# A change to a kernel

A Trainium2 kernel in raw Bass. Each change is traced through the code before it is run; then its result is given, and at the end why.

## The inputs

From the reference program:

~~~python
kernel_name = 'mk_hybrid_d1_jaxref_r8_8713a9'
~~~

The reference program's inputs, by name, type and shape:

~~~text
L0_attn_a_x: float32 [8, 256, 128]
L0_attn_a_Wq: float32 [128, 128]
L0_attn_a_bq: float32 [128]
L0_attn_a_Wk: float32 [128, 128]
L0_attn_a_bk: float32 [128]
L0_attn_a_Wv: float32 [128, 128]
L0_attn_a_bv: float32 [128]
L0_attn_a_Wo: float32 [128, 128]
L0_attn_a_bo: float32 [128]
L0_attn_b_W_K: float32 [16, 64, 128]
L0_attn_b_W_Q: float32 [16, 64, 128]
L0_attn_b_W_V: float32 [16, 64, 128]
L0_attn_b_W_O: float32 [128, 1024]
L0_ffn_centroids: float32 [8, 128]
L0_ffn_ln_g: float32 [8, 128]
L0_ffn_ln_b: float32 [8, 128]
L0_ffn_w1: float32 [8, 512, 128]
L0_ffn_b1: float32 [8, 512]
L0_ffn_w2: float32 [8, 128, 512]
L0_ffn_b2: float32 [8, 128]
~~~

## The kernel

This version passes the check below. Parts that the changes do not touch are left out, as marked.

~~~python
from contextlib import ExitStack
import concourse.bass as bass
from concourse import mybir
F32 = mybir.dt.float32
BF16 = mybir.dt.bfloat16
I32 = mybir.dt.int32
ALU = mybir.AluOpType
ACT = mybir.ActivationFunctionType
AX = mybir.AxisListType
P = 128
NB = 8
L = 256
T = L // P
NT = NB * T
D = 128
EPS = 1e-5
HA = 16
# ... lines 18 to 20 left out
NU = NT // 4
UL = 4 * P
W_A = P + L
SLOTS = 10
CHUNK = 2 * NB * P
PRODS = 3
PAIRED = (((0, 0), (2, 0), (4, 0), (6, 0)), ((1, 0), (3, 0), (5, 0), (7, 0), (0, 1)))
# ... lines 28 to 32 left out
NPAIR = HB // 2
STEPS = NPAIR // 2
# ... lines 35 to 37 left out
NE = 8
F = 512
FC = F // P
NTOK = NB * L
NSLOT = (NTOK + NE * (P - 1)) // P
NDYN = NSLOT - NE
JMAX = NTOK // P - 1
GT = 4
NG = NT // GT
ROW = 2 * D + 2
WP = F + FC + 2
XR, WR, YR = 8, 4, 4
XS_AT = WR * WP + XR * ROW + 2 * F
SKIP = 4096.0
C_ID, C_BEFORE, C_CAUSAL, C_FIRST, C_UPTO = 0, 128, 256, 384, 392
C_SLOT = C_UPTO + NE * NE
C_NEXT = C_SLOT + NDYN
C_FULL = C_NEXT + NDYN
C_TOKEN = C_FULL + JMAX
C_PART = C_TOKEN + NT
C_REGION = C_PART + 1
C_COLS = C_REGION + GT * NE
# ... lines 60 to 80 left out
    to = np.zeros((P, 2, 2 * HA), np.float32)
# ... lines 82 to 87 left out
def view(tile, offset, dims, rows=P):
    step = tile[:].ap[0][0]
    return bass.AP(tile, offset, [[step, rows]] + [list(d) for d in dims])
class Own:
    def __init__(self, eng, sem, per):
        self.eng, self.sem, self.per, self.n = eng, sem, per, 0
# ... lines 94 to 96 left out
    def after(self, ins):
        self.n += 1
        assert self.n <= self.per
        ins.then_inc(self.sem, 1)
        self.eng.wait_ge(self.sem, self.base + self.n)
def need(eng, sem, n):
    if not isinstance(n, int) or n > 0:
        eng.wait_ge(sem, n)
def hybrid_layer(nc, x_in, w_a, wo_a, b_a, bo_a, w_b, wo_b, cent, w1, w2, b2, sel_in, const, out):
    ctx = ExitStack()
    with ctx:
        def sb(name, shape, dt=F32):
            return ctx.enter_context(nc.sbuf_tensor(name, shape, dt))
# ... lines 110 to 113 left out
        ps = ctx.enter_context(nc.psum_tensor("ps", [P, 8 * 512], F32))
        wide = ps
        bank = [ps[:, (5 + i) * 512:(6 + i) * 512] for i in range(3)]
        cst = sb("cst", [P, C_COLS])
        ident = cst[:, C_ID:C_ID + P]
        xres = sb("xres", [P, NT * D])
# ... lines 120 to 124 left out
        stat = sb("stat", [P, NT * 6])
        mv = sb("mv", [P, NT * 2])
# ... lines 127 to 141 left out
        cent_s = sb("cent_s", [P, NE])
# ... lines 143 to 145 left out
        b2s = sb("b2s", [P, NE * D])
        before = sb("before", [P, P], BF16)
# ... lines 148 to 153 stand in the diff
        var2 = sb("var2", [P, NT])
        both = sb("both", [P, NT])
        root2 = sb("root2", [P, NT])
        plus = sb("plus", [P, NT])
        shift = sb("shift", [P, NT])
        pack = sb("pack", [P, NT * ROW])
        vTt = sb("vTt", [P, GT * P])
        amax = sb("amax", [P, NT])
        arg = sb("arg", [P, NT])
        ea = sb("ea", [P, NT])
        pick = sb("pick", [P, NT * NE])
        pick2 = sb("pick2", [P, NT * NE])
        pmax = sb("pmax", [P, NT])
        onehot = sb("onehot", [P, NT * NE], BF16)
        hsum = sb("hsum", [P, NG * NE], BF16)
        row_f = sb("row_f", [P, NT])
        row = sb("row", [P, NT], I32)
        over = sb("over", [P, NE * JMAX])
        total_s = sb("total_s", [P, NE])
        extra = sb("extra", [P, NE])
        upto = sb("upto", [P, NE * NE])
        end = sb("end", [P, NE])
        past = sb("past", [P, NDYN * NE])
        owner_f = sb("owner_f", [P, NDYN])
        own_w2 = sb("own_w2", [P, NDYN], I32)
        own_wp = sb("own_wp", [P, NDYN], I32)
        step_r = sb("step_r", [P, NE])
        step_v = sb("step_v", [P, NE])
        past2 = sb("past2", [P, NDYN * NE])
        first_f = sb("first_f", [P, NDYN])
        first_r = sb("first_r", [P, NDYN], I32)
        past3 = sb("past3", [P, NDYN * NE])
        valid = sb("valid", [P, NDYN])
        skip = sb("skip", [P, NSLOT])
# ... lines 188 to 193 left out
        x_dram = nc.dram_tensor("after_ffn", (NTOK, D), F32, kind="Internal").ap()
# ... lines 195 to 209 left out
        in_f, in_b, in_r, filled, in_back = sems("", "in_f in_b in_r filled in_back")
# ... lines 211 to 214 left out
        f_ld, f_wl = [sem(f"f_ld{i}") for i in range(XR)], [sem(f"f_wl{i}") for i in range(WR)]
# ... lines 216 to 218 left out
        own_ln, own_sm, own_sum, own_f = sems("own_", "ln sm sum f")
# ... lines 220 to 224 left out
        def landed(k, s, ring, total=NSLOT):
            return 16 * (k * ((total - 1 - s % ring) // ring + 1) + s // ring)
        def wait_all(eng, sem_list, k, total):
            for i, sm in enumerate(sem_list):
                eng.wait_ge(sm, landed(k + 1, i, len(sem_list), total))
        def w1_of(s):
# ... lines 231 to 237 stand in the diff
            return (b + j // STEPS, j % STEPS)
        def nth(n):
# ... lines 240 to 253 stand in the diff
            return (n[1] % 2 * 2 + x) * 2 * T
        def some(b):
            return not isinstance(b, int) or 0 <= b < NB
# ... lines 257 to 324 left out
        def _(pool):
# ... lines 326 to 336 left out
            def add_up(r):
# ... lines 338 to 345 left out
                nc.gpsimd.tensor_tensor(view(sum2, r % RP * 4 * P, [[2 * P, 2], [1, 2 * P]]),
                                        view(sum4, 0, [[4 * P, 2], [1, 2 * P]]),
                                        view(sum4, 2 * P, [[4 * P, 2], [1, 2 * P]]), ALU.add).then_inc(a_sum, 1)
            for r in range(NR):
                add_up(r)
            def powers(k, g):
                pool.wait_ge(f_ve, k * NG + g + 1)
# ... lines 353 to 365 stand in the diff
            def give_back(k, s, place):
                q = s % YR
                pool.wait_ge(f_ys, k * NSLOT + s + 1)
# ... lines 369 to 386 stand in the diff
                                        view(mhalf, 0, [[4, T], [1, 4]]), ALU.pow).then_inc(n_rs, 1)
            def divide(b, j):
                n = (b, j)
                for x in range(2):
                    pool.wait_ge(b_r, 2 * nth(n) + x + 1)
                    for t in range(T):
                        px = view(pb, p_at(n, x, 0, t), [[BLOCKS * P, 2], [1, (t + 1) * P]])
# ... lines 394 to 401 stand in the diff
                act.wait_ge(a_xT, u + 1)
                need(act, a_proj, 3 * (u - 1))
                nc.scalar.copy(xnT[:, u % 2 * UL:(u % 2 + 1) * UL], bank[0]).then_inc(a_xTs, 1)
            def projected(u, i):
# ... lines 406 to 410 left out
                nc.scalar.activation(dst, view(wide, (6, 7, 4)[i] * 512, [[P, 4], [1, P]]), ACT.Identity,
                                     bias=ba[:, i:i + 1]).then_inc(a_qkv, 1)
# ... lines 413 to 427 left out
            nc.scalar.copy(causal[:], cst[:, C_CAUSAL:C_CAUSAL + P]).then_inc(in_r, 1)
# ... lines 429 to 431 left out
            for u in range(NU):
                projected(u, 0)
                projected(u, 1)
                if u + 1 < NU:
                    turned(u + 1)
                projected(u, 2)
# ... lines 438 to 468 stand in the diff
                    act.wait_ge(f_tx, m + 1)
                    need(act, f_h, m - 1)
                    if s >= NE:
                        act.wait_ge(f_wl[(s - NE) % WR], landed(k, s - NE, WR, NDYN) + 16)
                    nc.scalar.activation(xsT[s % 2][:], turned_ps[s % 2][:, 0:P], ACT.Identity,
                                         bias=tile[:, c + F + FC + 1:c + F + FC + 2],
                                         scale=tile[:, c + F + FC:c + F + FC + 1]).then_inc(f_xs, 1)
                def hidden(s):
# ... lines 477 to 479 left out
                    need(act, f_y, m - 1)
                    for c in (0, 1):
                        last = nc.scalar.activation(hT[s % 2][:, c * P:(c + 1) * P],
# ... lines 483 to 496 stand in the diff
                for hh in range(2):
                    for t in range(T):
                        o, m = p_at(n, x, hh, t), m_at(n, x) + t * 2 + hh
                        c = (2 * x + hh) * 512 + t * P
                        last = nc.scalar.activation(pb[:, o:o + (t + 1) * P], wide[:, c:c + (t + 1) * P], ACT.Exp,
                                                    bias=nmax[:, m:m + 1], accum_out=psum[:, m:m + 1])
                last.then_inc(b_e, 1)
            def copy_p(n, x, hh):
                act.wait_ge(b_t, 4 * nth(n) + 2 * x + 2 - hh)
                need(act, b_pv, nth(n))
                c = (2 * x + hh) * BLOCKS * P
                nc.scalar.copy(pT[:, c:c + BLOCKS * P], bank[hh][:, 0:BLOCKS * P]).then_inc(b_pa, 1)
            def step(b, j):
                n, n1 = (b, j), at(b, j + 1)
                if ok(n):
                    copy_p(n, 0, 1)
                    copy_p(n, 0, 0)
                if ok(n1):
                    exp_b(n1, 0)
                if ok(n):
# ... lines 517 to 523 stand in the diff
            def turn_xn(u):
                pe.wait_ge(a_xn, u + 1)
                need(pe, a_xTs, u)
# ... lines 527 to 609 left out
            pe.wait_ge(a_qkv, 3 * NU)
            for i in range(3 * NR):
                expand(i)
                if i >= 8 and i % 3 == 2:
                    out_a((i - 8) // 3)
                if i == 8:
# ... lines 616 to 671 stand in the diff
                    need(pe, f_xs, m - 1)
                    nc.tensor.transpose(turned_ps[s % 2][:, 0:P], xs[s % XR][:, 0:D],
                                        ident).then_inc(f_tx, 1)
# ... lines 675 to 698 left out
                for s in range(NSLOT):
# ... lines 700 to 702 left out
                    if s > 0:
                        if s - 1 == NE - 2:
                            pe.wait_ge(f_tab, k + 1)
# ... lines 706 to 711 stand in the diff
                need(pe, b_pa, 3 * STEPS * b - 6)
                for t in range(T):
                    last = nc.tensor.transpose(bank[1][:, t * P:(t + 1) * P], xn[:, t * D:(t + 1) * D], ident)
# ... lines 715 to 749 left out
            def mask_b(x):
                for hh in range(2):
                    last = nc.tensor.matmul(view(wide, (2 * x + hh) * 512, [[2 * P, 2], [1, P]]), id_bf[:],
                                            view(causal, 0, [[0, 2], [1, P]]), start=False, stop=True,
                                            skip_group_check=True)
                last.then_inc(b_s, 1)
            def turn_p(n, x):
                pe.wait_ge(b_n, 2 * nth(n) + x + 1)
                for hh in (1, 0):
                    if x == 1:
# ... lines 760 to 765 stand in the diff
                        need(pe, b_pd, nth(n))
                        if n[1] == 1:
                            need(pe, b_x, n[0])
                    for c in range(BLOCKS):
                        o = p_at(n, x, hh, c)
                        last = nc.tensor.transpose(bank[hh][:, c * P:(c + 1) * P], pb[:, o:o + P], ident)
                    last.then_inc(b_t, 1)
            def values_b(n):
                pe.wait_ge(b_pa, 3 * nth(n) + 3)
                pe.wait_ge(b_pd, nth(n) + 1)
                pe.wait_ge(b_v, least(nth(n) + 3, NB * STEPS))
# ... lines 777 to 786 left out
            def step(b, j):
                n, n1, n2 = (b, j), at(b, j + 1), at(b, j + 2)
                bv = b + j // 2
                if ok(n1):
                    scores_b(n1, 0)
                    scores_b(n1, 1)
                    mask_b(0)
                if ok(n):
                    turn_p(n, 0)
                if ok(n1):
                    mask_b(1)
                if ok(n2):
                    project_qk(n2, 0)
                if some(bv) and j != 1 or some(b) and j == 1:
                    project_v(n, bv, (j + 2) % STEPS)
                if ok(n):
# ... lines 803 to 808 stand in the diff
                    out_proj_b(n)
                if ok(n):
# ... lines 811 to 817 stand in the diff
            def xtile(b, t):
                return xres[:, bass.ds((t * NB + b) * D, D)]
            def statistics(tiles, cols, done):
# ... lines 821 to 826 left out
                lo = tiles[0]
# ... lines 828 to 935 left out
            residual_a(NU - 1)
            fo = Own(dve, own_f, 1000)
# ... lines 938 to 1059 stand in the diff
                    need(dve, f_st[q], landed(k, s, YR))
                    t = xs[s % XR]
                    b2e = b2s[:, s * D:(s + 1) * D] if s < NE else b2s[:, bass.ds(at_e[s - NE] // FC, D)]
# ... lines 1063 to 1075 left out
                def finish(s):
                    dve.wait_ge(f_y, k * NSLOT + s + 1)
                    t = xs[s % XR]
                    nc.vector.scalar_tensor_tensor(ys[s % YR][:], wide[:, s % 2 * 512:s % 2 * 512 + D],
                                                   t[:, 2 * D:2 * D + 1], t[:, D:2 * D], ALU.mult,
                                                   ALU.add).then_inc(f_ys, 1)
                for s in range(NSLOT):
                    if s == NE:
                        at_e = loaded(own_w2, mybir.EngineType.DVE, (NE - 1) * F)
                    before_y(s)
                    hidden(s)
# ... lines 1087 to 1092 stand in the diff
                                    ALU.mult).then_inc(b_w, 1)
            def norm_b(b):
# ... lines 1095 to 1134 left out
            def step(b, j):
                n, n1, n2 = (b, j), at(b, j + 1), at(b, j + 2)
                bv = b + j // 2
                if ok(at(b, j - 1)):
                    copy_z(at(b, j - 1))
                if ok(n):
                    invert(n, 1)
                if ok(n1):
                    max_b(n1, 0)
                    max_b(n1, 1)
                if ok(n2):
                    copy_qk(n2, 0)
                if some(bv) and j != 1 or some(b) and j == 1:
                    copy_v(n, (j + 2) % STEPS)
                if ok(n):
                    copy_p(n)
                if ok(n1):
                    invert(n1, 0)
                if j == 1 and some(b + 1):
                    copy_xT(b + 1)
                if ok(n2):
                    copy_qk(n2, 1)
                if j == 0 and some(b - 1):
# ... lines 1158 to 1163 stand in the diff
                statistics([t * NB + 4 * q + i for t in range(T) for i in range(4)], [[NB, T], [1, 4]], n_ve)
                if q == 0:
# ... lines 1166 to 1172 stand in the diff
    import concourse.bacc as bacc
    from concourse.bass_utils import run_bass_kernel_spmd as run
# ... lines 1175 to 1200 left out
~~~

## The check

Each version is built for the chip and then run in the instruction-level simulator with its race detector on. The run must end, and the outputs must be finite and agree with the reference within bounds. A version can fail by a data race, a semaphore race, a deadlock, NaN or inf, wrong values, a read of memory that it has not written, or a refusal by the build. The simulator fills memory that was never written with NaN and refuses most reads of bytes that still belong to an earlier tile.

## Change 1, to the kernel above

~~~diff
--- before.py
+++ after.py
@@ -148,6 +148,7 @@
         ones_bf = sb("ones_bf", [P, P], BF16)
         region = sb("region", [1, GT * NE], BF16)
         zero = sb("zero", [P, 8 * ROW])
+        fmv = sb("fmv", [P, NT * 2])
         vv = sb("vv", [P, 2 * NT])
         rr = sb("rr", [P, 2 * NT])
         rv = sb("rv", [P, NT])
@@ -231,7 +232,8 @@
             return (wps, s * WP) if s < NE else (wring[(s - NE) % WR], 0)
         jb = wide[:, 4 * 512:5 * 512]
         wb_ = [wide[:, i * 512:(i + 1) * 512] for i in range(5)]
-        aff_ps, rank_at, total_ps = (wb_[2], bank[1]), (7 * 512, 3 * 512), wb_[0]
+        aff_at, rank_at = [[n * 512 + 384 + g * GT * NE for g in range(NG)] for n in (2, 3)]
+        total_at = 3 * 512 + 256
         turned_ps = (bank[0], wb_[2])
         hid_act, hid_dve = (bank[1], wb_[3]), (bank[2], wb_[4])
         def at(b, j):
@@ -240,14 +242,13 @@
             return n[0] * STEPS + n[1]
         def ok(n):
             return not isinstance(n[0], int) or 0 <= n[0] < NB
-        def all_steps(eng, step, lead, tail):
-            for i in range(-lead, STEPS):
+        def all_steps(step, lead, tail):
+            for i in range(-lead, NB * STEPS + tail):
                 step(*at(0, i))
-            with eng.Fori(1, NB - 1) as b:
-                for j in range(STEPS):
-                    step(b, j)
-            for i in range(STEPS + tail):
-                step(*at(NB - 1, i))
+        def group_at(n):
+            return divmod(nth(n) - 2 * STEPS - 1, 2 * STEPS)
+        def place_of(k, p):
+            return p if k == 0 else p % GT // 2 * NB + p // GT * 2 + p % 2
         def p_at(n, x, hh, t):
             return ((n[1] % 2 * 2 + x) * 2 + hh) * BLOCKS * P + t * P
         def m_at(n, x):
@@ -353,13 +354,14 @@
                 c = 2 * g * GT
                 nc.gpsimd.tensor_tensor(rr[:, c:c + 2 * GT], vv[:, c:c + 2 * GT], mhalf[:, 0:2 * GT],
                                         ALU.pow).then_inc(f_rs, 1)
-            def dispatch(k, g):
+            def dispatch(k, g, tiles=range(GT)):
                 n = k * NG + g + 1
                 pool.wait_ge(f_row, n)
                 pool.wait_ge(f_vh, n)
                 pool.wait_ge(f_res, n)
                 pool.wait_ge(f_al, n)
-                for t in range(g * GT, (g + 1) * GT):
+                for i in tiles:
+                    t = g * GT + i
                     nc.gpsimd.indirect_dma_start(
                         out=xs_dram, out_offset=bass.IndirectOffsetOnAxis(ap=row[:, t:t + 1], axis=0),
                         in_=pack[:, t * ROW:(t + 1) * ROW], in_offset=None).then_inc(f_sent, 16)
@@ -369,18 +371,13 @@
                 nc.gpsimd.indirect_dma_start(
                     out=place, out_offset=bass.IndirectOffsetOnAxis(ap=dest[q][:, 0:1], axis=0),
                     in_=ys[q][:], in_offset=None, bounds_check=NTOK - 1, oob_is_err=False).then_inc(f_st[q], 16)
-            def ffn(k, place):
-                if k == 0:
-                    pool.wait_ge(filled, 16)
-                for i in range(XR):
-                    need(pool, f_ld[i], landed(k, i, XR))
-                for g in range(NG):
-                    powers(k, g)
-                for g in range(NG):
-                    dispatch(k, g)
-                for s in range(NSLOT):
-                    give_back(k, s, place)
-            ffn(0, x_dram)
+            pool.wait_ge(filled, 16)
+            for g in range(NG):
+                powers(0, g)
+            for g in range(NG):
+                dispatch(0, g)
+            for s in range(NSLOT):
+                give_back(0, s, x_dram)
             for q in range(2):
                 pool.wait_ge(n_ve, q + 1)
                 nc.gpsimd.tensor_tensor(view(rstd, 4 * q, [[NB, T], [1, 4]]), view(veps, 4 * q, [[NB, T], [1, 4]]),
@@ -394,8 +391,22 @@
                         last = nc.gpsimd.tensor_tensor(
                             px, px, view(prec, m_at(n, x) + t * 2, [[1, 2], [0, (t + 1) * P]]), ALU.mult)
                     last.then_inc(b_n, 1)
-            all_steps(pool, divide, 0, 0)
-            ffn(1, out.rearrange("b l d -> (b l) d"))
+            def step(b, j):
+                n = (b, j)
+                divide(b, j)
+                h, d = group_at(n)
+                if 0 <= h < NG - 1 and d == 2:
+                    powers(1, h)
+                if 1 <= h and d < GT:
+                    dispatch(1, h - 1, [d])
+            for i in range(XR):
+                pool.wait_ge(f_ld[i], landed(1, i, XR))
+            all_steps(step, 0, 0)
+            powers(1, NG - 1)
+            dispatch(1, NG - 2)
+            dispatch(1, NG - 1)
+            for s in range(NSLOT):
+                give_back(1, s, out.rearrange("b l d -> (b l) d"))
         @block.scalar
         def _(act):
             def turned(u):
@@ -438,31 +449,24 @@
             sum_values()
             for t in range(T):
                 exps_a(t)
+            def residual(k, g):
+                n = k * NG + g + 1
+                act.wait_ge(f_cf, n)
+                for t in range(g * GT, (g + 1) * GT):
+                    x = place_of(k, t) * D
+                    last = nc.scalar.activation(pack[:, t * ROW + D:t * ROW + 2 * D], xres[:, x:x + D],
+                                                ACT.Identity, bias=shift[:, t:t + 1], scale=plus[:, t:t + 1])
+                last.then_inc(f_res, 1)
+            def turned_v(k, g):
+                n = k * NG + g
+                act.wait_ge(f_vT, n + 1)
+                need(act, f_aff, n)
+                nc.scalar.copy(vTt[:], bank[k][:]).then_inc(f_vTs, 1)
+            def exps(k, g):
+                act.wait_ge(f_am, k * NG + g + 1)
+                nc.scalar.activation(ea[:, g * GT:(g + 1) * GT], arg[:, g * GT:(g + 1) * GT],
+                                     ACT.Exp).then_inc(f_ea, 1)
             def ffn(k):
-                def residual(g):
-                    n = k * NG + g + 1
-                    act.wait_ge(f_cf, n)
-                    for t in range(g * GT, (g + 1) * GT):
-                        last = nc.scalar.activation(pack[:, t * ROW + D:t * ROW + 2 * D], xres[:, t * D:(t + 1) * D],
-                                                    ACT.Identity, bias=shift[:, t:t + 1], scale=plus[:, t:t + 1])
-                    last.then_inc(f_res, 1)
-                def turned(g):
-                    n = k * NG + g
-                    act.wait_ge(f_vT, n + 1)
-                    need(act, f_aff, n)
-                    nc.scalar.copy(vTt[:], bank[0][:]).then_inc(f_vTs, 1)
-                def exps(g):
-                    act.wait_ge(f_am, k * NG + g + 1)
-                    nc.scalar.activation(ea[:, g * GT:(g + 1) * GT], arg[:, g * GT:(g + 1) * GT],
-                                         ACT.Exp).then_inc(f_ea, 1)
-                if k:
-                    act.wait_ge(f_sent, k * NT * 16)
-                for g in range(NG + 1):
-                    if g < NG:
-                        residual(g)
-                        turned(g)
-                    if g > 0:
-                        exps(g - 1)
                 def normed(s):
                     m = k * NSLOT + s
                     tile, c = w1_of(s)
@@ -483,14 +487,19 @@
                                                     hid_act[s % 2][:, c * P:(c + 1) * P], ACT.Relu,
                                                     bias=tile[:, b + F + c:b + F + c + 1])
                     last.then_inc(f_ha, 1)
-                if k == 0:
-                    act.wait_ge(in_f, 4 * 16)
                 normed(0)
                 normed(1)
                 for s in range(NSLOT):
                     hidden(s)
                     if s + 2 < NSLOT:
                         normed(s + 2)
+            for g in range(NG + 1):
+                if g < NG:
+                    residual(0, g)
+                    turned_v(0, g)
+                if g > 0:
+                    exps(0, g - 1)
+            act.wait_ge(in_f, 4 * 16)
             ffn(0)
             def exp_b(n, x):
                 act.wait_ge(b_mx, 2 * nth(n) + x + 1)
@@ -517,7 +526,17 @@
                     copy_p(n, 1, 1)
                 if ok(n1):
                     exp_b(n1, 1)
-            all_steps(act, step, 1, 0)
+                h, d = group_at(n)
+                if 0 <= h < NG - 1 and d == 3:
+                    turned_v(1, h)
+                    residual(1, h)
+                if 0 <= h < NG - 1 and d == 6:
+                    exps(1, h)
+            act.wait_ge(f_sent, NT * 16)
+            all_steps(step, 1, 0)
+            residual(1, NG - 1)
+            turned_v(1, NG - 1)
+            exps(1, NG - 1)
             ffn(1)
         @block.tensor
         def _(pe):
@@ -616,56 +635,43 @@
                     total(1)
             out_a(NR - 2)
             out_a(NR - 1)
+            def turn_v(k, g):
+                pe.wait_ge(f_vh, k * NG + g + 1)
+                need(pe, f_vTs, k * NG + g)
+                for i in range(GT):
+                    t = g * GT + i
+                    last = nc.tensor.transpose(bank[k][:, i * P:(i + 1) * P], pack[:, t * ROW:t * ROW + D], ident)
+                last.then_inc(f_vT, 1)
+            def affinity(k, g):
+                pe.wait_ge(f_vTs, k * NG + g + 1)
+                for i in range(GT):
+                    c = aff_at[g] + i * NE
+                    last = nc.tensor.matmul(wide[:, c:c + NE], vTt[:, i * P:(i + 1) * P], cent_s[:], start=True, stop=True)
+                last.then_inc(f_aff, 1)
+            def rank(k, g):
+                pe.wait_ge(f_oh, k * NG + g + 1)
+                need(pe, f_hs, k * NG + g)
+                c = g * GT * NE
+                to, at = wide, rank_at[g]
+                nc.tensor.matmul(to[:, at:at + GT * NE], before[:], onehot[:, c:c + GT * NE], start=True,
+                                 stop=False, skip_group_check=True)
+                for i in range(GT - 1):
+                    nc.tensor.matmul(view(to, at + (i + 1) * NE, [[NE, GT - 1 - i], [1, NE]]), ones_bf[:],
+                                     view(onehot, c + i * NE, [[0, GT - 1 - i], [1, NE]]), start=False, stop=False,
+                                     skip_group_check=True)
+                for h in range(g):
+                    nc.tensor.matmul(view(to, at, [[NE, GT], [1, NE]]), ones_bf[:],
+                                     view(hsum, h * NE, [[0, GT], [1, NE]]), start=False, stop=False,
+                                     skip_group_check=True)
+                nc.tensor.matmul(to[:, at:at + GT * NE], ones_bf[0:1, :], region[:], start=False, stop=True,
+                                 skip_group_check=True).then_inc(f_rank, 1)
+            def totals(k):
+                pe.wait_ge(f_hs, (k + 1) * NG)
+                for h in range(NG):
+                    last = nc.tensor.matmul(wide[:, total_at:total_at + NE], ones_bf[:],
+                                            hsum[:, h * NE:(h + 1) * NE], start=h == 0, stop=h == NG - 1)
+                last.then_inc(f_total, 1)
             def ffn(k):
-                def turn_v(g):
-                    pe.wait_ge(f_vh, k * NG + g + 1)
-                    need(pe, f_vTs, k * NG + g)
-                    for i in range(GT):
-                        t = g * GT + i
-                        last = nc.tensor.transpose(bank[0][:, i * P:(i + 1) * P], pack[:, t * ROW:t * ROW + D], ident)
-                    last.then_inc(f_vT, 1)
-                def affinity(g):
-                    pe.wait_ge(f_vTs, k * NG + g + 1)
-                    for i in range(GT):
-                        t = g * GT + i
-                        last = nc.tensor.matmul(aff_ps[g % 2][:, i * NE:(i + 1) * NE], vTt[:, i * P:(i + 1) * P], cent_s[:],
-                                                start=True, stop=True)
-                    last.then_inc(f_aff, 1)
-                def rank(g):
-                    pe.wait_ge(f_oh, k * NG + g + 1)
-                    need(pe, f_hs, k * NG + g)
-                    need(pe, f_row, k * NG + g - 1)
-                    c = g * GT * NE
-                    to, at = wide, rank_at[g % 2]
-                    nc.tensor.matmul(to[:, at:at + GT * NE], before[:], onehot[:, c:c + GT * NE], start=True,
-                                     stop=False, skip_group_check=True)
-                    for i in range(GT - 1):
-                        nc.tensor.matmul(view(to, at + (i + 1) * NE, [[NE, GT - 1 - i], [1, NE]]), ones_bf[:],
-                                         view(onehot, c + i * NE, [[0, GT - 1 - i], [1, NE]]), start=False, stop=False,
-                                         skip_group_check=True)
-                    for h in range(g):
-                        nc.tensor.matmul(view(to, at, [[NE, GT], [1, NE]]), ones_bf[:],
-                                         view(hsum, h * NE, [[0, GT], [1, NE]]), start=False, stop=False,
-                                         skip_group_check=True)
-                    nc.tensor.matmul(to[:, at:at + GT * NE], ones_bf[0:1, :], region[:], start=False, stop=True,
-                                     skip_group_check=True).then_inc(f_rank, 1)
-                def totals():
-                    pe.wait_ge(f_hs, (k + 1) * NG)
-                    for h in range(NG):
-                        last = nc.tensor.matmul(total_ps[:, 0:NE], ones_bf[:],
-                                                hsum[:, h * NE:(h + 1) * NE], start=h == 0, stop=h == NG - 1)
-                    last.then_inc(f_total, 1)
-                if k == 0:
-                    pe.wait_ge(a_x, NU)
-                    pe.wait_ge(in_r, 1)
-                    pe.wait_ge(in_f, 4 * 16)
-                for g in range(NG + 1):
-                    if g < NG:
-                        turn_v(g)
-                        affinity(g)
-                    if g > 0:
-                        rank(g - 1)
-                totals()
                 def turn_x(s):
                     m = k * NSLOT + s
                     pe.wait_ge(f_ld[s % XR], landed(k, s, XR) + 16)
@@ -706,6 +712,16 @@
                             at_e = loaded(own_w2, mybir.EngineType.PE, (NE - 1) * F)
                         output(s - 1)
                 output(NSLOT - 1)
+            pe.wait_ge(a_x, NU)
+            pe.wait_ge(in_r, 1)
+            pe.wait_ge(in_f, 4 * 16)
+            for g in range(NG + 1):
+                if g < NG:
+                    turn_v(0, g)
+                    affinity(0, g)
+                if g > 0:
+                    rank(0, g - 1)
+            totals(0)
             ffn(0)
             def turn_xb(b):
                 pe.wait_ge(b_xn, b + 1)
@@ -760,6 +776,9 @@
                         pe.wait_ge(b_pa, 3 * nth(n) + 2 - hh)
                     elif hh == 1:
                         need(pe, b_pa, 3 * nth(n))
+                        h, d = group_at(n)
+                        if 0 <= h < NG - 1 and d == 4:
+                            pe.wait_ge(f_vTs, NG + h + 1)
                         if n[1] == 2:
                             need(pe, b_xTs, least(n[0] + 2, NB))
                     else:
@@ -803,6 +822,14 @@
                     turn_p(n, 1)
                 if ok(n2):
                     project_qk(n2, 1)
+                h, d = group_at(n)
+                if 0 <= h < NG - 1 and d == 3:
+                    pe.wait_ge(b_pa, 3 * nth(n) + 3)
+                    turn_v(1, h)
+                if 0 <= h < NG - 1 and d == 4:
+                    affinity(1, h)
+                if 0 <= h < NG - 1 and d == 6:
+                    rank(1, h)
                 if j == 1 and some(b + 1):
                     turn_xb(b + 1)
                 if j == 0 and some(b - 1):
@@ -811,7 +838,11 @@
                     values_b(n)
             pe.wait_ge(f_ys, NSLOT)
             pe.wait_ge(b_w, 1)
-            all_steps(pe, step, 3, 1)
+            all_steps(step, 3, 1)
+            turn_v(1, NG - 1)
+            affinity(1, NG - 1)
+            rank(1, NG - 1)
+            totals(1)
             ffn(1)
         @block.vector
         def _(dve):
@@ -938,122 +969,111 @@
             fo.turn(0)
             def experts_of(tile, lo, n):
                 return tile[:, lo * NE:(lo + n) * NE].rearrange("p (t e) -> p t e", e=NE)
+            def means(k, g):
+                lo = g * GT
+                for t in range(lo, lo + GT):
+                    x = place_of(k, t) * D
+                    last = nc.vector.bn_stats(stat[:, t * 6:(t + 1) * 6], xres[:, x:x + D])
+                fo.after(last)
+                for t in range(lo, lo + GT):
+                    last = nc.vector.bn_aggr(fmv[:, t * 2:(t + 1) * 2], stat[:, t * 6:(t + 1) * 6])
+                fo.after(last)
+            def spread(g):
+                lo = g * GT
+                var = view(fmv, 2 * lo + 1, [[2, GT]])
+                one, two = vv[:, 2 * lo:2 * lo + GT], vv[:, 2 * lo + GT:2 * lo + 2 * GT]
+                fo.after(nc.vector.tensor_scalar(one, var, EPS, None, ALU.add))
+                fo.after(nc.vector.reciprocal(rv[:, lo:lo + GT], one))
+                fo.after(nc.vector.tensor_tensor(var2[:, lo:lo + GT], var, rv[:, lo:lo + GT], ALU.mult))
+                nc.vector.tensor_scalar(two, var2[:, lo:lo + GT], EPS, None, ALU.add).then_inc(f_ve, 1)
+            def norm(k, g):
+                lo = g * GT
+                own = slice(lo, lo + GT)
+                r1, r2 = rr[:, 2 * lo:2 * lo + GT], rr[:, 2 * lo + GT:2 * lo + 2 * GT]
+                dve.wait_ge(f_rs, k * NG + g + 1)
+                nc.vector.tensor_tensor(both[:, own], r1, r2, ALU.mult)
+                nc.vector.tensor_scalar(plus[:, own], r1, 1.0, None, ALU.add)
+                fo.after(nc.vector.scalar_tensor_tensor(shift[:, own], view(fmv, 2 * lo, [[2, GT]]), -1.0, r1,
+                                                        ALU.mult, ALU.mult))
+                nc.vector.tensor_tensor(root2[:, own], vv[:, 2 * lo + GT:2 * lo + 2 * GT], r2,
+                                        ALU.mult).then_inc(f_cf, 1)
+                for t in range(lo, lo + GT):
+                    x = place_of(k, t) * D
+                    last = nc.vector.tensor_scalar(pack[:, t * ROW:t * ROW + D], xres[:, x:x + D],
+                                                   fmv[:, 2 * t:2 * t + 1], both[:, t:t + 1], ALU.subtract, ALU.mult)
+                last.then_inc(f_vh, 1)
+            def choose(k, g):
+                lo = g * GT
+                own = slice(lo, lo + GT)
+                dve.wait_ge(f_aff, k * NG + g + 1)
+                aff = view(wide, aff_at[g], [[NE, GT], [1, NE]])
+                fo.after(nc.vector.tensor_reduce(amax[:, own], aff, AX.X, ALU.max))
+                fo.after(nc.vector.tensor_tensor(experts_of(pick, lo, GT), aff, view(amax, lo, [[1, GT], [0, NE]]),
+                                                 ALU.is_equal))
+                fo.after(nc.vector.tensor_tensor(experts_of(pick2, lo, GT), experts_of(pick, lo, GT),
+                                                 view(cst, C_FIRST, [[0, GT], [1, NE]]), ALU.mult))
+                fo.after(nc.vector.tensor_reduce(pmax[:, own], experts_of(pick2, lo, GT), AX.X, ALU.max))
+                nc.vector.tensor_tensor(experts_of(onehot, lo, GT), experts_of(pick2, lo, GT),
+                                        view(pmax, lo, [[1, GT], [0, NE]]), ALU.is_equal).then_inc(f_oh, 1)
+            def count(k, g):
+                lo = g * GT
+                own = slice(lo, lo + GT)
+                dve.wait_ge(f_oh, k * NG + g + 1)
+                with nc.allow_low_precision(reason="counts of at most GT, exact in bfloat16"):
+                    nc.vector.tensor_reduce(hsum[:, g * NE:(g + 1) * NE], view(onehot, lo * NE, [[1, NE], [NE, GT]]),
+                                            AX.X, ALU.add).then_inc(f_hs, 1)
+                fo.after(nc.vector.scalar_tensor_tensor(arg[:, own], amax[:, own], -1.0, root2[:, own],
+                                                        ALU.mult, ALU.mult))
+                nc.vector.tensor_scalar(arg[:, own], arg[:, own], 80.0, None, ALU.min).then_inc(f_am, 1)
+            def place(k, g):
+                lo = g * GT
+                own = slice(lo, lo + GT)
+                dve.wait_ge(f_rank, k * NG + g + 1)
+                fo.after(nc.vector.tensor_tensor(experts_of(pick, lo, GT), view(wide, rank_at[g], [[NE, GT], [1, NE]]),
+                                                 experts_of(onehot, lo, GT), ALU.mult))
+                fo.after(nc.vector.tensor_reduce(row_f[:, own], experts_of(pick, lo, GT), AX.X, ALU.add))
+                nc.vector.tensor_copy(row[:, own], row_f[:, own]).then_inc(f_row, 1)
+                dve.wait_ge(f_ea, k * NG + g + 1)
+                fo.after(nc.vector.tensor_scalar(pmax[:, own], ea[:, own], 1.0, None, ALU.add))
+                nc.vector.reciprocal(view(pack, lo * ROW + 2 * D, [[ROW, GT]]), pmax[:, own]).then_inc(f_al, 1)
+            def tables(k):
+                dve.wait_ge(f_total, k + 1)
+                total = wide[:, total_at:total_at + NE]
+                ov = over[:].rearrange("p (e j) -> p e j", j=JMAX)
+                nc.vector.tensor_copy(total_s[:], total)
+                fo.after(nc.vector.tensor_tensor(ov, view(wide, total_at, [[1, NE], [0, JMAX]]),
+                                                 view(cst, C_FULL, [[0, NE], [1, JMAX]]), ALU.is_gt))
+                fo.after(nc.vector.tensor_reduce(extra[:], ov, AX.X, ALU.add))
+                up = upto[:].rearrange("p (a b) -> p a b", b=NE)
+                fo.after(nc.vector.tensor_tensor(up, view(cst, C_UPTO, [[NE, NE], [1, NE]]),
+                                                 view(extra, 0, [[0, NE], [1, NE]]), ALU.mult))
+                nc.vector.tensor_scalar(step_r[:], extra[:], -float(P), float(NTOK), ALU.mult, ALU.add)
+                fo.after(nc.vector.tensor_reduce(end[:], up, AX.X, ALU.add))
+                pa = past[:].rearrange("p (s e) -> p s e", e=NE)
+                fo.after(nc.vector.tensor_tensor(pa, view(end, 0, [[0, NDYN], [1, NE]]),
+                                                 view(cst, C_SLOT, [[1, NDYN], [0, NE]]), ALU.is_le))
+                fo.after(nc.vector.tensor_reduce(owner_f[:], pa, AX.X, ALU.add))
+                nc.vector.tensor_scalar(own_wp[:], owner_f[:], float(NE - 1), float(WP), ALU.min, ALU.mult)
+                fo.after(nc.vector.tensor_scalar(own_w2[:], owner_f[:], float(NE - 1), float(F), ALU.min, ALU.mult))
+                pa2 = past2[:].rearrange("p (s e) -> p s e", e=NE)
+                fo.after(nc.vector.tensor_tensor(pa2, pa, view(step_r, 0, [[0, NDYN], [1, NE]]), ALU.mult))
+                fo.after(nc.vector.tensor_reduce(first_f[:], pa2, AX.X, ALU.add))
+                fo.after(nc.vector.tensor_tensor(first_f[:], first_f[:], cst[:, C_NEXT:C_NEXT + NDYN], ALU.add))
+                nc.vector.tensor_scalar(first_r[:], first_f[:], float(NE * NTOK - P), None,
+                                        ALU.min).then_inc(f_tab, 1)
+                nc.vector.tensor_scalar(skip[:, 0:NE], total_s[:], cst[:, C_PART:C_PART + 1], SKIP, ALU.is_le,
+                                        ALU.mult)
+                nc.vector.tensor_tensor(step_v[:, 0:NE - 1], total_s[:, 1:NE], total_s[:, 0:NE - 1], ALU.subtract)
+                fo.after(nc.vector.memset(step_v[:, NE - 1:NE], -4.0 * NTOK))
+                fo.after(nc.vector.scalar_tensor_tensor(step_v[:], extra[:], float(P), step_v[:], ALU.mult, ALU.add))
+                pa3 = past3[:].rearrange("p (s e) -> p s e", e=NE)
+                fo.after(nc.vector.tensor_tensor(pa3, pa, view(step_v, 0, [[0, NDYN], [1, NE]]), ALU.mult))
+                fo.after(nc.vector.tensor_reduce(valid[:], pa3, AX.X, ALU.add))
+                fo.after(nc.vector.scalar_tensor_tensor(valid[:], valid[:], total_s[:, 0:1],
+                                                        cst[:, C_NEXT:C_NEXT + NDYN], ALU.add, ALU.subtract))
+                fo.after(nc.vector.tensor_scalar(skip[:, NE:], valid[:], cst[:, C_PART:C_PART + 1], SKIP, ALU.is_le,
+                                                 ALU.mult))
             def ffn(k):
-                def spread(g):
-                    lo = g * GT
-                    for t in range(lo, lo + GT):
-                        last = nc.vector.bn_stats(stat[:, t * 6:(t + 1) * 6], xres[:, t * D:(t + 1) * D])
-                    fo.after(last)
-                    for t in range(lo, lo + GT):
-                        last = nc.vector.bn_aggr(mv[:, t * 2:(t + 1) * 2], stat[:, t * 6:(t + 1) * 6])
-                    fo.after(last)
-                    var = view(mv, 2 * lo + 1, [[2, GT]])
-                    one, two = vv[:, 2 * lo:2 * lo + GT], vv[:, 2 * lo + GT:2 * lo + 2 * GT]
-                    fo.after(nc.vector.tensor_scalar(one, var, EPS, None, ALU.add))
-                    fo.after(nc.vector.reciprocal(rv[:, lo:lo + GT], one))
-                    fo.after(nc.vector.tensor_tensor(var2[:, lo:lo + GT], var, rv[:, lo:lo + GT], ALU.mult))
-                    nc.vector.tensor_scalar(two, var2[:, lo:lo + GT], EPS, None, ALU.add).then_inc(f_ve, 1)
-                def norm(g):
-                    lo = g * GT
-                    own = slice(lo, lo + GT)
-                    r1, r2 = rr[:, 2 * lo:2 * lo + GT], rr[:, 2 * lo + GT:2 * lo + 2 * GT]
-                    dve.wait_ge(f_rs, k * NG + g + 1)
-                    nc.vector.tensor_tensor(both[:, own], r1, r2, ALU.mult)
-                    nc.vector.tensor_scalar(plus[:, own], r1, 1.0, None, ALU.add)
-                    fo.after(nc.vector.scalar_tensor_tensor(shift[:, own], view(mv, 2 * lo, [[2, GT]]), -1.0, r1,
-                                                            ALU.mult, ALU.mult))
-                    nc.vector.tensor_tensor(root2[:, own], vv[:, 2 * lo + GT:2 * lo + 2 * GT], r2,
-                                            ALU.mult).then_inc(f_cf, 1)
-                    for t in range(lo, lo + GT):
-                        last = nc.vector.tensor_scalar(pack[:, t * ROW:t * ROW + D], xres[:, t * D:(t + 1) * D],
-                                                       mv[:, 2 * t:2 * t + 1], both[:, t:t + 1], ALU.subtract, ALU.mult)
-                    last.then_inc(f_vh, 1)
-                def choose(g):
-                    lo = g * GT
-                    own = slice(lo, lo + GT)
-                    dve.wait_ge(f_aff, k * NG + g + 1)
-                    aff = experts_of(aff_ps[g % 2], 0, GT)
-                    fo.after(nc.vector.tensor_reduce(amax[:, own], aff, AX.X, ALU.max))
-                    fo.after(nc.vector.tensor_tensor(experts_of(pick, lo, GT), aff, view(amax, lo, [[1, GT], [0, NE]]),
-                                                     ALU.is_equal))
-                    fo.after(nc.vector.tensor_tensor(experts_of(pick2, lo, GT), experts_of(pick, lo, GT),
-                                                     view(cst, C_FIRST, [[0, GT], [1, NE]]), ALU.mult))
-                    fo.after(nc.vector.tensor_reduce(pmax[:, own], experts_of(pick2, lo, GT), AX.X, ALU.max))
-                    nc.vector.tensor_tensor(experts_of(onehot, lo, GT), experts_of(pick2, lo, GT),
-                                            view(pmax, lo, [[1, GT], [0, NE]]), ALU.is_equal).then_inc(f_oh, 1)
-                    dve.wait_ge(f_oh, k * NG + g + 1)
-                    with nc.allow_low_precision(reason="counts of at most GT, exact in bfloat16"):
-                        nc.vector.tensor_reduce(hsum[:, g * NE:(g + 1) * NE], view(onehot, lo * NE, [[1, NE], [NE, GT]]),
-                                                AX.X, ALU.add).then_inc(f_hs, 1)
-                    fo.after(nc.vector.scalar_tensor_tensor(arg[:, own], amax[:, own], -1.0, root2[:, own],
-                                                            ALU.mult, ALU.mult))
-                    nc.vector.tensor_scalar(arg[:, own], arg[:, own], 80.0, None, ALU.min).then_inc(f_am, 1)
-                def place(g):
-                    lo = g * GT
-                    own = slice(lo, lo + GT)
-                    dve.wait_ge(f_rank, k * NG + g + 1)
-                    fo.after(nc.vector.tensor_tensor(experts_of(pick, lo, GT), view(wide, rank_at[g % 2], [[NE, GT], [1, NE]]),
-                                                     experts_of(onehot, lo, GT), ALU.mult))
-                    fo.after(nc.vector.tensor_reduce(row_f[:, own], experts_of(pick, lo, GT), AX.X, ALU.add))
-                    nc.vector.tensor_copy(row[:, own], row_f[:, own]).then_inc(f_row, 1)
-                    dve.wait_ge(f_ea, k * NG + g + 1)
-                    fo.after(nc.vector.tensor_scalar(pmax[:, own], ea[:, own], 1.0, None, ALU.add))
-                    nc.vector.reciprocal(view(pack, lo * ROW + 2 * D, [[ROW, GT]]), pmax[:, own]).then_inc(f_al, 1)
-                def tables():
-                    dve.wait_ge(f_total, k + 1)
-                    total = total_ps[:, 0:NE]
-                    ov = over[:].rearrange("p (e j) -> p e j", j=JMAX)
-                    nc.vector.tensor_copy(total_s[:], total)
-                    fo.after(nc.vector.tensor_tensor(ov, view(wide, 0, [[1, NE], [0, JMAX]]),
-                                                     view(cst, C_FULL, [[0, NE], [1, JMAX]]), ALU.is_gt))
-                    fo.after(nc.vector.tensor_reduce(extra[:], ov, AX.X, ALU.add))
-                    up = upto[:].rearrange("p (a b) -> p a b", b=NE)
-                    fo.after(nc.vector.tensor_tensor(up, view(cst, C_UPTO, [[NE, NE], [1, NE]]),
-                                                     view(extra, 0, [[0, NE], [1, NE]]), ALU.mult))
-                    nc.vector.tensor_scalar(step_r[:], extra[:], -float(P), float(NTOK), ALU.mult, ALU.add)
-                    fo.after(nc.vector.tensor_reduce(end[:], up, AX.X, ALU.add))
-                    pa = past[:].rearrange("p (s e) -> p s e", e=NE)
-                    fo.after(nc.vector.tensor_tensor(pa, view(end, 0, [[0, NDYN], [1, NE]]),
-                                                     view(cst, C_SLOT, [[1, NDYN], [0, NE]]), ALU.is_le))
-                    fo.after(nc.vector.tensor_reduce(owner_f[:], pa, AX.X, ALU.add))
-                    nc.vector.tensor_scalar(own_wp[:], owner_f[:], float(NE - 1), float(WP), ALU.min, ALU.mult)
-                    fo.after(nc.vector.tensor_scalar(own_w2[:], owner_f[:], float(NE - 1), float(F), ALU.min, ALU.mult))
-                    pa2 = past2[:].rearrange("p (s e) -> p s e", e=NE)
-                    fo.after(nc.vector.tensor_tensor(pa2, pa, view(step_r, 0, [[0, NDYN], [1, NE]]), ALU.mult))
-                    fo.after(nc.vector.tensor_reduce(first_f[:], pa2, AX.X, ALU.add))
-                    fo.after(nc.vector.tensor_tensor(first_f[:], first_f[:], cst[:, C_NEXT:C_NEXT + NDYN], ALU.add))
-                    nc.vector.tensor_scalar(first_r[:], first_f[:], float(NE * NTOK - P), None,
-                                            ALU.min).then_inc(f_tab, 1)
-                    nc.vector.tensor_scalar(skip[:, 0:NE], total_s[:], cst[:, C_PART:C_PART + 1], SKIP, ALU.is_le,
-                                            ALU.mult)
-                    nc.vector.tensor_tensor(step_v[:, 0:NE - 1], total_s[:, 1:NE], total_s[:, 0:NE - 1], ALU.subtract)
-                    fo.after(nc.vector.memset(step_v[:, NE - 1:NE], -4.0 * NTOK))
-                    fo.after(nc.vector.scalar_tensor_tensor(step_v[:], extra[:], float(P), step_v[:], ALU.mult, ALU.add))
-                    pa3 = past3[:].rearrange("p (s e) -> p s e", e=NE)
-                    fo.after(nc.vector.tensor_tensor(pa3, pa, view(step_v, 0, [[0, NDYN], [1, NE]]), ALU.mult))
-                    fo.after(nc.vector.tensor_reduce(valid[:], pa3, AX.X, ALU.add))
-                    fo.after(nc.vector.scalar_tensor_tensor(valid[:], valid[:], total_s[:, 0:1],
-                                                            cst[:, C_NEXT:C_NEXT + NDYN], ALU.add, ALU.subtract))
-                    fo.after(nc.vector.tensor_scalar(skip[:, NE:], valid[:], cst[:, C_PART:C_PART + 1], SKIP, ALU.is_le,
-                                                     ALU.mult))
-                if k == 0:
-                    dve.wait_ge(a_x, NU)
-                    nc.vector.tensor_copy(view(pack, 2 * D + 1, [[ROW, NT]]), cst[:, C_TOKEN:C_TOKEN + NT])
-                else:
-                    dve.wait_ge(b_x, NB)
-                    dve.wait_ge(f_sent, NT * 16)
-                spread(0)
-                spread(1)
-                for g in range(NG + 2):
-                    if g < NG:
-                        norm(g)
-                    if g + 2 < NG:
-                        spread(g + 2)
-                    if 0 <= g - 1 < NG:
-                        choose(g - 1)
-                    if 0 <= g - 2:
-                        place(g - 2)
-                tables()
                 def before_y(s):
                     q = s % YR
                     dve.wait_ge(f_ld[s % XR], landed(k, s, XR) + 16)
@@ -1087,6 +1107,23 @@
                     if s > 0:
                         finish(s - 1)
                 finish(NSLOT - 1)
+            dve.wait_ge(a_x, NU)
+            nc.vector.tensor_copy(view(pack, 2 * D + 1, [[ROW, NT]]), cst[:, C_TOKEN:C_TOKEN + NT])
+            for g in range(2):
+                means(0, g)
+                spread(g)
+            for g in range(NG + 2):
+                if g < NG:
+                    norm(0, g)
+                if g + 2 < NG:
+                    means(0, g + 2)
+                    spread(g + 2)
+                if 0 <= g - 1 < NG:
+                    choose(0, g - 1)
+                    count(0, g - 1)
+                if 0 <= g - 2:
+                    place(0, g - 2)
+            tables(0)
             ffn(0)
             dve.wait_ge(in_b, 2 * 16)
             nc.vector.tensor_scalar(wb[:, 0:HB * DHB], wb[:, 0:HB * DHB], float(DHB) ** -0.5, None,
@@ -1158,6 +1195,21 @@
                     residual_b(b - 1)
                 if j == 0 and some(b) and some(b + 1):
                     norm_b(b + 1)
+                h, d = group_at(n)
+                if 0 <= h < NG - 1:
+                    if d == 0:
+                        dve.wait_ge(b_x, 2 * h + 2)
+                        means(1, h)
+                    if d == 1:
+                        spread(h)
+                    if d == 2:
+                        norm(1, h)
+                    if d == 5:
+                        choose(1, h)
+                    if d == 6:
+                        count(1, h)
+                if 0 <= h < NG - 2 and d == 7:
+                    place(1, h)
             for q in range(2):
                 dve.wait_ge(in_x[q], 32)
                 dve.wait_ge(in_x[q + 2], 32)
@@ -1166,7 +1218,19 @@
                     dve.wait_ge(n_rs, 1)
                     norm_b(0)
             dve.wait_ge(n_rs, 2)
-            all_steps(dve, step, 3, 1)
+            dve.wait_ge(f_sent, NT * 16)
+            nc.vector.tensor_copy(view(pack, 2 * D + 1, [[GT * ROW, NG], [2 * ROW, T], [ROW, 2]]),
+                                  view(cst, C_TOKEN, [[2, NG], [NB, T], [1, 2]]))
+            all_steps(step, 3, 1)
+            dve.wait_ge(b_x, NB)
+            means(1, NG - 1)
+            spread(NG - 1)
+            place(1, NG - 2)
+            norm(1, NG - 1)
+            choose(1, NG - 1)
+            count(1, NG - 1)
+            place(1, NG - 1)
+            tables(1)
             ffn(1)
 def kernel(**inputs):
     import numpy as np
~~~

### Trace

1. The hunks in order.
 - New SBUF tensor `fmv` of [P, 32] fp32, 128 B per partition.
 - `aff_at` and `rank_at` become per-group offsets in banks 2 and 3, at column 384 + 32g. `total_at` is bank 3, column 256.
 - `all_steps` is fully unrolled. `group_at` and `place_of` are new.
 - Pool: `dispatch` takes tiles; `powers`/`dispatch` of k=1 move into attention steps.
 - Scalar: `residual`, `turned_v`, `exps` are hoisted, use `bank[k]` and `place_of`, and are interleaved for k=1.
 - PE: `turn_v`, `affinity`, `rank`, `totals` are hoisted and interleaved; `rank` loses its `f_row` wait; `turn_p` gains an `f_vTs` wait.
 - Vector: `means`, `spread`, `norm`, `choose`, `count`, `place`, `tables` likewise; the token column of `pack` is rewritten for k=1.

2. Numbers. NT=16, GT=4, NG=4, NB=8, HA=16. NPAIR and HB are in left-out lines; STEPS = NPAIR//2. `project_v` uses `(j + 2) % STEPS` and `bv = b + j // 2`, and `turn_p` tests `n[1] == 2`, so STEPS is 4 and there are 32 steps. `group_at(n)` is divmod(nth−9, 8): h=0 begins at nth 9, h=1 at 17, h=2 at 25, with d=7 of h=2 at nth 32. nth 32 is (8,0), the tail step of PE and Vector only (tail 1). Scalar and Pool end at nth 31, d=6 of h=2, so `exps(1,2)` is issued there.

3. Which batches does group h need? `place_of(1,p)` = p%4//2*8 + p//4*2 + p%2: group 0 gives 0, 1, 8, 9, so batches 0 and 1, both halves, since `xtile` puts (b,t) at t*NB+b. Group 3 gives 6, 7, 14, 15. `means(1,h)` waits `b_x` ≥ 2h+2. `residual_b(b-1)` at j==0 handles batch b−1: batch 1 at (2,0), nth 8. d=0 is nth 9, (2,1), so the issue is later. Group 2 waits 6: batch 5 at (6,0)=24, before 25. Group 3 after the loop waits 8; batch 7 at (8,0)=32. These close.

4. Token ids: the view iterates g with stride GT*ROW, then T with 2*ROW, then 2 with ROW: tile p = 4g+2t+i, and the constant at 2g+8t+i. This equals `place_of`. The row order changes ranks within an expert but tokens are carried by the column, so the scatter returns to the right rows. `dve.wait_ge(f_sent, NT*16)` closes the read by the k=0 dispatch.

5. PSUM: does attention use columns 384+ of banks 2 and 3? `exp_b` reads `c = (2x+hh)*512 + t*P`, width (t+1)*P: t=0 covers 0–127, t=1 covers 128–383. So scores take 0–383 of banks 0–3, leaving 384–511 free in each. `aff_at` in bank 2: 384, 416, 448, 480, each 32 wide, ending at 512. `rank_at` likewise in bank 3. `total_at` 3*512+256 overlaps the scores of bank 3, but comes after the loop.

6. Does a `start=True` there clear pending score accumulation? Bank 2 is x=1, hh=0. The Trainium skill's PSUM page says a first matmul clears the written bits of the whole 2 KiB bank on the quadrants written, so a group open in that bank would be overwritten by its next matmul. Scores are open between `scores_b(n1,1)` and `mask_b(1)`, which is `start=False`. The PE step runs scores, `mask_b(0)`, `turn_p(n,0)`, `mask_b(1)`, ..., `turn_p(n,1)`, `project_qk`, then `affinity`/`rank`. At that point the scores for n1 are closed by `mask_b(1)`. The next step's scores open afresh. Data stays; only bits are cleared. This closes.
 - Conversely, is a rank group open over scores? `rank` is one contiguous run on the PE, so no.
 - The writes of `project_qk`, `out_proj_b` and `values_b` stand in omitted lines; `bank[2]` and bank 4 are among the remaining places.

7. PSUM bank conflict: while PE writes affinity into bank 2 at d=4, Scalar may run `exp_b(n1,1)` reading banks 2 and 3. Different columns of one bank and quadrant, different engines. The skill says any two engines in one bank × quadrant in one cycle raise a collision even at disjoint columns. What orders them?
 - PE at step n: `turn_p(n,1)` waits `b_n` ≥ 2nth(n)+2, the divide for n. `affinity(1,h)` then waits `f_vTs` ≥ NG+h+1. Scalar issues `turned_v(1,h)` at d==3 after `exp_b(n1,1)` of that step. At d=4, `exp_b(n1,1)` comes after `copy_p(n,1,1)`; PE's `affinity` at d=4 follows `turn_p(n,1)` and needs no `exp_b(n1,1)`.
 - So PE may write bank 2 columns 384+ while Scalar reads bank 2. Whether the check counts disjoint columns is the question. The passing code already has something alike: `mask_b(0)` and `mask_b(1)` write whole banks per x, so x=0 banks {0,1} and x=1 banks {2,3} are separate. `turn_p` into `bank[hh]` is read only after `b_t`.

8. Does the same pattern reach Vector against Scalar? At d=5 `choose(1,h)` reads bank 2 by Vector while Scalar's `exp_b(n1,1)` reads bank 2. In Vector's step order, `choose` follows `max_b(n1,1)`, which releases `b_mx` that `exp_b(n1,1)` awaits. Nothing stops both reads from coinciding. Both are reads, with no address in common; by address there is no race, and the check names races between accesses to the same memory. The simulator's treatment of same-bank disjoint columns is not stated by the Trainium skill; only the chip's is.

9. `bank[1]` (k=1) for `turn_v`. At d=3, `turn_v(1,h)` follows `pe.wait_ge(b_pa, 3*nth+3)`: all three Scalar copies of step n are done, `copy_p(n,1,1)` last, from `bank[1]`. Vector's `copy_p` covers the remaining `bank[0]`. Then at (b,j) with nth 12, j=0: `turn_xb` writes `bank[1]` only at j==1, and d=3 gives nth ≡ 0 mod 4, so j=0. Next write to `bank[1]`: `turn_p(n,0)`, hh=1, at d=4, guarded by `f_vTs` ≥ NG+h+1. That guard sits under `elif hh == 1` for x=0, where it belongs. Between them at d=3: `out_proj_b` and `values_b` come later in step j=0; their bank is left out. `copy_p` hh=1 reads come after `b_t`. Closed on the visible lines.
 - Last group: `turn_v(1,3)` after the loop writes `bank[1]` after step (8,0); last prior reader `copy_p(n,1,1)` for nth 31, awaited by `values_b` (`b_pa` ≥ 96) at step 31. Closed.

10. Deadlock walk, h=0. Vector: d=0 `means`, d=1 `spread` → `f_ve`; Pool d=2 `powers` after `divide` of nth 11; Vector d=2 `norm` waits `f_rs`, in the step nth 11. Vector has already done `invert(n,1)` for nth 11 in that step, so `divide(11)` can finish and `powers` follows. Scalar d=3 `turned_v` waits `f_vT`, which PE gives at the end of step 12 after `values_b`-independent work: it needs `b_pa` = 3*12+3, issued by Scalar earlier in step 12. PE also passed `project_qk(n2,1)`, needing Vector copies. `exp_b(n1,1)` precedes. Closed. `residual` waits `f_cf` from d=2.
 - d=4: affinity waits `f_vTs`; d=5 `choose` waits `f_aff`; d=6 `count`; PE d=6 `rank` waits `f_oh` (d=5) and `f_hs` ≥ NG+h, meaning the earlier group. `need(f_hs, NG+0)` is 4, met by k=0. d=6 `exps` waits `f_am` from Vector's `count` at d=6; Vector needs nothing from Scalar after it in that step. d=7 `place` waits `f_rank` and `f_ea`. Pool dispatch of h−1 at d=0..3 of group h waits `f_row`, `f_al`. Group 2's `place` is skipped in the loop and runs after, before `norm(1,3)`; Pool's order `powers(1,3)` then `dispatch(1,2)` then `dispatch(1,3)` suits Vector's `spread(3)`, `place(1,2)`, `norm(1,3)`. Closed.
 - Pool group 3: nth 33 and up never occur, so dispatches at h≥1 cover groups 0 (nth 17–20) and 1 (25–28). Group 2 is whole after the loop. h=3 is never reached. Each once.

11. Scalar's `act.wait_ge(f_sent, NT*16)` moves before the loop; `pack` residual writes are safe. Vector `place` overwrites `row` for k=1, and `f_sent` covers k=0's reads. `xs_dram` for k=1 is rewritten while k=0 loads may read: Pool waits `f_ld[i]` ≥ `landed(1,i,XR)` before the loop. Closed.

12. `rank` lost its `f_row` wait. Offsets are distinct per group within k; across k, the write for k=1 overwrites the k=0 read, done before Vector's `tables(0)`. PE reaches it after `f_ys` ≥ NSLOT. In k=0, though, `rank(g)` writes bank 3 while Vector's `place(g−1)` reads other columns of bank 3, and `affinity(g+1)` writes bank 2 while `choose(g)` reads it; formerly two banks alternated. Again, same bank, disjoint columns, deliberate on every group.
 - `start=True` of `rank(g+1)` clears bits only; earlier ranks' data remain. `totals(0)` at 256 of bank 3 likewise.

13. `ffn(0)` uses `turned_ps[1]` = `wb_[2]` and `hid_act[1]` = `wb_[3]`, the banks of aff, rank and total. `turn_x(1)` writes bank 2 columns 0–127, disjoint from 384. `hid_act[1]` in bank 3 takes columns 0–255, since c is 0 and 1; total sits at 256–263. Disjoint by one column. Formerly total stood in bank 0. For k=1, `totals(1)` at 256 overwrites score columns read by `exp_b`, long complete through `b_pa`.
 - In k=1, `turn_x(0)` writes `bank[0]` after the loop; its reader Vector `copy_p` was awaited by `b_pd`, and its last reader, `residual_b(7)`, comes before the `norm(1,3)` whose `f_vh` `turn_v(1,3)` awaits. Closed.

14. `fo = Own(dve, own_f, 1000)`: `after` asserts at most 1000. Per group about 2+3+1+4+1+3 = 14, 8 groups = 112, tables about 15 each, plus ffn: fits. `fo.turn(0)` suffices. Other `Own` counters, such as those on `own_ln` and `own_sm`, stand in left-out lines.

15. Operand legality: `xres[:, x:x+D]` replaces static slices, `view(aff)` reads PSUM with one PSUM input, `pick` is SBUF. The token view's 4 dims with partition: both sides [4,2,2]. Legal. `mv` split to `fmv` frees attention's `norm_b` from clobbering; `stat` is shared, `means` versus `statistics`, but both on Vector, with `fo.after` waits in `means` and `lno.after` waits in `statistics`; `statistics` runs before the loop. Same-engine reuse of `pick`, `pmax` between groups uses own slices.

16. Weighing. Visible waits cover the data paths, slots and order. Riskiest new access is PE writing bank 2 or 3 at column 384 while Scalar reads scores in 0–383. The check's "PSUM bank conflict" could count it. `wide` matmul of k=0 does the same under every group. No line orders the Scalar reads or the k=0 pairs; the address ranges alone separate them. Also risky is `turn_v` on `bank[1]`, closed by `pe.wait_ge(b_pa, 3 * nth(n) + 3)` and `pe.wait_ge(f_vTs, NG + h + 1)`. The forecast is a pass, with a bank conflict the main alternative.

Verdict before the run: it passes the check (chance of passing: 62 in 100).

### Result

The version failed with a data race.

~~~text
PsumBankConflict: PSUM bank conflict (core 0): PE WRITE(ps) and the earlier DVE READ(ps) both use PSUM bank 2, partitions 0-31, and nothing orders them: the earlier instruction is DVE instruction #198 and engine PE is only synchronized with DVE instructions through #185.
Prior Instruction I-6509 : DVE TensorReduce wait:S[f_aff]>=1 out=[dt.float32@amax_set:[[16, 128], [1, 4]]] in=[dt.float32@ps_set+1408:[[4096, 128], [8, 4], [1, 8]]] op=AluOpType.max axis=AxisListType.X  update:S[own_f]++1
Current Instruction I-2585 :  PE Matmult wait:S[f_vTs]>=2 out=[dt.float32@ps_set+1440:[[4096, 128], [1, 8]]] in=[dt.float32@cent_s_set:[[8, 128], [1, 8]], dt.float32@vTt_set:[[512, 128], [1, 128]]] start_tensor_calc=True stop_tensor_calc=True tile_size=(128, 128) tile_position=(0, 0) 
~~~

## Trying a fix

Step 12 found it: `choose(0, 0)` reads column 1408 (384 of bank 2) after `f_aff>=1`, while `affinity(0, 1)` writes 1440 behind `f_vTs>=2` alone. Steps 7, 8 and 13 name the same slip against scores and in bank 3; separate columns are not enough.

~~~diff
--- before.py
+++ after.py
@@ -233,6 +233,7 @@
         jb = wide[:, 4 * 512:5 * 512]
         wb_ = [wide[:, i * 512:(i + 1) * 512] for i in range(5)]
-        aff_at, rank_at = [[n * 512 + 384 + g * GT * NE for g in range(NG)] for n in (2, 3)]
-        total_at = 3 * 512 + 256
+        aff_at = [6 * 512 + 384 + g * GT * NE for g in range(NG)]
+        rank_at = [[n * 512 + 384 + g * GT * NE for g in range(NG)] for n in (3, 6)]
+        total_at = 0
         turned_ps = (bank[0], wb_[2])
         hid_act, hid_dve = (bank[1], wb_[3]), (bank[2], wb_[4])
@@ -645,4 +646,5 @@
             def affinity(k, g):
                 pe.wait_ge(f_vTs, k * NG + g + 1)
+                need(pe, f_oh, k * NG + g)
                 for i in range(GT):
                     c = aff_at[g] + i * NE
@@ -652,6 +654,7 @@
                 pe.wait_ge(f_oh, k * NG + g + 1)
                 need(pe, f_hs, k * NG + g)
+                need(pe, f_row, k * NG + g)
                 c = g * GT * NE
-                to, at = wide, rank_at[g]
+                to, at = wide, rank_at[k][g]
                 nc.tensor.matmul(to[:, at:at + GT * NE], before[:], onehot[:, c:c + GT * NE], start=True,
                                  stop=False, skip_group_check=True)
@@ -780,4 +783,8 @@
                         if 0 <= h < NG - 1 and d == 4:
                             pe.wait_ge(f_vTs, NG + h + 1)
+                        if 0 <= h < NG - 1 and d == 5:
+                            pe.wait_ge(f_oh, NG + h + 1)
+                        if 0 <= h < NG - 2 and d == 7:
+                            pe.wait_ge(f_row, NG + h + 1)
                         if n[1] == 2:
                             need(pe, b_xTs, least(n[0] + 2, NB))
@@ -828,6 +835,8 @@
                     turn_v(1, h)
                 if 0 <= h < NG - 1 and d == 4:
+                    pe.wait_ge(b_pa, 3 * nth(n) + 3)
                     affinity(1, h)
                 if 0 <= h < NG - 1 and d == 6:
+                    pe.wait_ge(b_pa, 3 * nth(n) + 3)
                     rank(1, h)
                 if j == 1 and some(b + 1):
@@ -1030,5 +1039,5 @@
                 own = slice(lo, lo + GT)
                 dve.wait_ge(f_rank, k * NG + g + 1)
-                fo.after(nc.vector.tensor_tensor(experts_of(pick, lo, GT), view(wide, rank_at[g], [[NE, GT], [1, NE]]),
+                fo.after(nc.vector.tensor_tensor(experts_of(pick, lo, GT), view(wide, rank_at[k][g], [[NE, GT], [1, NE]]),
                                                  experts_of(onehot, lo, GT), ALU.mult))
                 fo.after(nc.vector.tensor_reduce(row_f[:, own], experts_of(pick, lo, GT), AX.X, ALU.add))
@@ -1205,9 +1214,9 @@
                     if d == 2:
                         norm(1, h)
-                    if d == 5:
+                    if d == 4:
                         choose(1, h)
                     if d == 6:
                         count(1, h)
-                if 0 <= h < NG - 2 and d == 7:
+                if 0 <= h < NG - 2 and d == 6:
                     place(1, h)
             for q in range(2):
~~~

`f_oh` and `f_row` order each group's write after the previous read. In attention, affinity and rank use bank 6 past column 384 after `b_pa`; `choose` and `place` read one step sooner, and `turn_p` waits for them. Totals return to bank 0. The new waits form no cycle on printed lines. Bank 6 likely has no other user in left-out lines; that and a fault hidden elsewhere in the unrolled loop are the risks. Chance of passing: 66 in 100.

The patched version passed the check.

The run confirms that ordering each group's PE write after the previous read removes the conflict; it was not run on a chip. The patch cures the fault and keeps the interleaving. It gives up the k=0 overlap of `affinity` with the previous `choose` and of `rank` with the previous `place`, and `turn_p` gains waits on `f_oh` at d=5 and on `f_row` at d=7. No hunk was tested alone, and whether bank 6 has users in attention beyond the printed ones, such as `turn_p` and `turn_xb`, rests on left-out lines.

## Why change 1 failed

The deciding rule is the PSUM page's: a TensorE write and a VectorE read in one bank × quadrant at once raise `PSUM_COLLISION`, and the reader mostly gets wrong data, even at disjoint columns. The check follows it. Before the change, `aff_ps[g % 2]` alternated banks 2 and 6, and a bank came back two groups later, after `rank(g - 2)` had waited for that group's `f_oh`.

The trace in hindsight. Step 12 reached the very pair, "`affinity(g+1)` writes bank 2 while `choose(g)` reads it; formerly two banks alternated", and then let it go as "same bank, disjoint columns, deliberate". Step 16 repeated that address ranges alone separate them and still forecast a pass.

The assumption, made in step 8, was that the check works by address. The printed check lists a data race without that limit: neither step 8's "accesses to the same memory" nor the "PSUM bank conflict" that step 16 quotes from it stands there. Step 7 had already stated that on the chip disjoint columns do not help. The same page counts a VectorE read against a ScalarE read as well, so step 8's "Both are reads" gives no safety on a chip. Following `f_vTs` back to `norm(0, 1)`, which Vector issues before `choose(0, 0)`, would have shown that no wait covers the read.

Step 7's comfort that attention keeps its banks apart by x says nothing of the new writer in banks 2 and 3. Nor does `mask_b` write whole banks, as that step says: its view covers columns 0–127 and 256–383 of each. That score conflict for k=1, and `rank(0, g)` against `place(0, g-1)` in bank 3, are likely further faults, which no run showed. The patched version removes both: the k=1 groups leave banks 2 and 3 for bank 6, and `rank` waits for `f_row` again. Step 13 also closed `hid_act` against the totals by columns alone, and columns 0–255 and 256–263 adjoin rather than stand one column apart. Step 2 wrongly puts `NPAIR` in left-out lines: `NPAIR = HB // 2` is printed, and only `HB` is left out.

To carry over. When a change packs outputs that used to alternate between PSUM banks into separate columns of one bank, look for an order between any two accesses to it by different engines, such as each PE write and the previous group's reader, since disjoint columns of a bank and quadrant still collide.
